# A change to a kernel

A Trainium2 kernel in Tile for eight cores. Each change is traced through the code before it is run; then its result is given, and at the end why.

## The inputs

From the reference program:

~~~python
kernel_name = 'mk_flamingo_gated_d2_seqx_r8_06e8e5'
~~~

The reference program's inputs, by name, type and shape, before any split over the cores:

~~~text
x: bfloat16 [32, 128, 128]
ctx_1024: bfloat16 [32, 128, 128]
g_xattn: bfloat16 [2]
g_ffn: bfloat16 [2]
L0_xattn_Wq: bfloat16 [128, 128]
L0_xattn_bq: bfloat16 [128]
L0_xattn_Wk: bfloat16 [128, 128]
L0_xattn_bk: bfloat16 [128]
L0_xattn_Wv: bfloat16 [128, 128]
L0_xattn_bv: bfloat16 [128]
L0_xattn_Wo: bfloat16 [128, 128]
L0_xattn_bo: bfloat16 [128]
L0_ffn_Wg: bfloat16 [128, 8]
L0_ffn_W1: bfloat16 [8, 128, 256]
L0_ffn_W2: bfloat16 [8, 256, 128]
L1_xattn_Wq: bfloat16 [128, 128]
L1_xattn_Wkv: bfloat16 [128, 256]
L1_ffn_gate_w: bfloat16 [8, 128]
L1_ffn_w1: bfloat16 [8, 128, 512]
L1_ffn_b1: bfloat16 [8, 512]
L1_ffn_w2: bfloat16 [8, 512, 128]
L1_ffn_b2: bfloat16 [8, 128]
~~~

## The kernel

This version passes the check below. Parts that the changes do not touch are left out, as marked.

~~~python
import numpy as np
import ml_dtypes
import concourse.bass as bass
import concourse.tile as tile
from concourse import mybir
from concourse.kernels.custom_comms.mesh import (
    tile_mesh_allgather_device,
    tile_mesh_alltoall_device,
)
BF = mybir.dt.bfloat16
F16 = mybir.dt.float16
F32 = mybir.dt.float32
I32 = mybir.dt.int32
U32 = mybir.dt.uint32
ACT = mybir.ActivationFunctionType
ALU = mybir.AluOpType
AX = mybir.AxisListType
NB = 4
P = 128
H = 16
E = 8
CAP = 512
KEY_SHIFT = 10
STEPS = (61200, 3600, 212, 13, 1, 0)
NS = len(STEPS) - 1
SAFE = 60.0
EXP_SET = "natural_log_exp_and_others"
USE_IF = True
IF_ENGINES = (mybir.EngineType.PE, mybir.EngineType.DVE, mybir.EngineType.Activation)
Y0_DVE = (6, 7)
DG_POOL = (3, 6)
SPLIT = 2
TOK_GROUPS = ((0, 2), (2, 4))
GROUPS = [list(range(8))]
def input_shard_spec():
    return {"x": (("core_a", "core_b", "hbm"), None, None),
            "ctx_1024": (("core_a", "core_b", "hbm"), None, None)}
def _consts():
    p = np.arange(P)
# ... lines 40 to 58 left out
    def pack(d, dt):
        off, cols, o = {}, [], 0
        for k, v in d.items():
            v = np.asarray(v, np.float64)
            off[k] = (o, o + v.shape[1])
            o += v.shape[1]
            cols.append(v)
        return np.ascontiguousarray(np.concatenate(cols, 1).astype(dt)), off
    return pack(a, ml_dtypes.bfloat16), pack(b, ml_dtypes.bfloat16), pack(f, np.float32)
def kernel(tc, ins, outs):
# ... lines 69 to 75 left out
    with st:
# ... lines 77 to 79 left out
        ps_s = st.enter_context(tc.psum_pool(name="ps_s", bufs=2))
        ps_a = st.enter_context(tc.psum_pool(name="ps_a", bufs=4))
        def T(shape, dt, name):
            return cp.tile(shape, dt, name=name)
        def W(shape, dt, name, bufs=2):
            return wk.tile(shape, dt, name=name, bufs=bufs)
        def PS(shape, dt, name):
            return ps_a.tile(shape, dt, name=name, tag="a")
        def BS(b):
            return slice(b * P, (b + 1) * P)
        ct = [T(s, F32 if i == 2 else BF, f"ct{i}") for i, (_, s, _) in enumerate(consts)]
        def C(i, k):
            o = consts[i][2][k]
            return ct[i][:, o[0]:o[1]]
# ... lines 94 to 102 left out
        wq1p = T([P, 2, 2, 64], BF, "wq1p")
# ... lines 104 to 137 left out
        gw_sb = T([E, P], BF, "gw_sb")
        nc.sync.dma_start(out=gw_sb[:], in_=ins["L1_ffn_gate_w"][:, :])
        b2_sb = T([E, P], BF, "b2_sb")
        nc.sync.dma_start(out=b2_sb[:], in_=ins["L1_ffn_b2"][:, :])
        w1_1 = T([P, E, 512], BF, "w1_1")
        nc.sync.dma_start(out=w1_1[:], in_=ins["L1_ffn_w1"][:, :, :].rearrange("e d f -> d e f"))
        w1_r = T([P, E, 512], BF, "w1_r")
        nc.sync.dma_start(out=w1_r[:], in_=ins["L1_ffn_w1"][:, P - 1:P, :].rearrange("e d f -> d e f").broadcast_to([P, E, 512]))
        w2_1 = T([P, E, 4, P], BF, "w2_1")
        nc.sync.dma_start(out=w2_1[:], in_=ins["L1_ffn_w2"][:, :, :].rearrange("e (p c) d -> p e c d", c=4))
        ident = C(0, "ident")
        ident32 = C(2, "ident32")
        ones_r = T([1, P], BF, "ones_r")
        nc.vector.memset(ones_r[:], 1.0)
        eps = T([P, 1], F32, "eps")
        nc.vector.memset(eps[:], 1e-5)
        eidx = T([P, NB, E], U32, "eidx")
        for e in range(E):
            nc.gpsimd.memset(eidx[:, :, e:e + 1], E - 1 - e)
        ident8 = T([P, P, E], BF, "ident8")
        nc.gpsimd.tensor_copy(ident8[:], ident.unsqueeze(2).to_broadcast([P, P, E]))
        mex = T([P, 2, P], BF, "mex")
        nc.gpsimd.memset(mex[:], 0.0)
        nc.gpsimd.tensor_tensor(w1_1[:], w1_1[:], w1_r[:], ALU.subtract)
        nc.sync.dma_start(out=w1_1[P - 1:P].rearrange("o e f -> o (e f)"), in_=ins["L1_ffn_b1"][:, :].rearrange("(o e) f -> o (e f)", o=1))
        xn_d = T([P, NB, P], BF, "xn_d")
        nc.gpsimd.memset(xn_d[:, :, P - 1:P], 1.0)
        class LN:
            def __init__(self, xs, name, raw=None):
                self.xs, self.raw, self.name = xs, raw, name
                self.mv = T([P, NB, 2], F32, "mv" + name)
                self.rstd = T([P, NB, 1], F32, "rstd" + name)
                self.xt = T([P, NB, P], BF, "xt" + name)
                self.xns, self.pl, self.st, self.nm, self.nb, self.ex = {}, {}, {}, {}, {}, {}
                if raw is not None:
                    self.pr = T([P, NB, E], F32, "pr" + name)
            def stats_only(self, b):
                stt = W([P, 6], F32, "stt", bufs=4)
                nc.vector.bn_stats(stt[:], self.xs[:, b, :])
                nc.vector.bn_aggr(self.mv[:, b, :], stt[:])
            def bn(self, b):
                self.st[b] = W([P, 6], F32, "stt", bufs=4)
                nc.vector.bn_stats(self.st[b][:], self.xs[:, b, :])
            def aggr(self, b):
                nc.vector.bn_aggr(self.mv[:, b, :], self.st[b][:])
            def stats(self, bs):
                for b in bs:
                    self.bn(b)
                for b in bs:
                    self.aggr(b)
            def rstds(self, r):
                nc.scalar.activation(self.rstd[:, r], self.mv[:, r, 1:2], ACT.Ln, bias=eps[:, 0:1])
                nc.scalar.activation(self.rstd[:, r], self.rstd[:, r], ACT.Exp, scale=-0.5)
            def negmax(self, r, pl):
                self.pl[r.start] = pl
                nm = W([P, r.stop - r.start, 1], F32, "nm")
                self.nm[r.start] = nm
                nc.vector.tensor_reduce(nm[:], pl, axis=AX.X, op=ALU.max, negate=True)
            def nbias(self, r):
                nb = W([P, r.stop - r.start, 1], F32, "nb")
                self.nb[r.start] = nb
                nc.vector.tensor_tensor(nb[:], self.nm[r.start][:], self.rstd[:, r], ALU.mult)
            def softmax_a(self, r):
                ex = W([P, r.stop - r.start, E], F32, "ex")
                self.ex[r.start] = ex
                for b in range(r.start, r.stop):
                    i = b - r.start
                    nc.scalar.activation(ex[:, i], self.pl[r.start][:, i], ACT.Exp, bias=self.nb[r.start][:, i], scale=self.rstd[:, b])
            def softmax_b(self, r):
                n = r.stop - r.start
                ex = self.ex[r.start]
                rs = W([P, n, 1], F32, "rs")
                nc.vector.tensor_reduce(rs[:], ex[:], axis=AX.X, op=ALU.add)
                yield
                nc.vector.reciprocal(rs[:], rs[:])
                yield
                nc.vector.tensor_tensor(self.pr[:, r], ex[:], rs[:].to_broadcast([P, n, E]), ALU.mult)
            def xn(self, b):
                self.xns[b] = W([P, P], BF, "xn", bufs=4)
                nc.vector.tensor_scalar(self.xns[b][:], self.xs[:, b, :], self.mv[:, b, 0:1], self.rstd[:, b, :], ALU.subtract, ALU.mult)
            def xn_t(self, b, pt):
                nc.tensor.transpose(pt, self.xns[b][:], ident)
        def kproj(wkp, bias, hf, kb):
            pk = PS([P, 512], F32, "pk")
            nc.tensor.matmul(pk[:], lhsT=wkp[:, hf].rearrange("p s r -> p (s r)"), rhs=ctxT[:], start=True, stop=True)
            nc.scalar.activation(kb[:, hf, :], pk[:], ACT.Identity, bias=bias)
        def kmask(kt, hf, kb):
            for j in range(4):
                nc.vector.tensor_scalar(kt[:, hf, j, :], kb[:, hf, :], C(2, "mask")[:, j:j + 1], None, ALU.mult)
        def vproj(wv, v):
            pv = PS([P, NB, P], F32, "pv")
            for b in range(NB):
                nc.tensor.matmul(pv[:, b, :], lhsT=ctxT[:, BS(b)], rhs=wv, start=True, stop=True)
            return lambda: nc.vector.tensor_copy(v[:].rearrange("p b h e -> p (b h) e")[:, :, 0:8], pv[:].rearrange("p b (h e) -> p (b h) e", e=8))
        vs = [T([P, NB, H, 9], BF, f"v{i}") for i in range(2)]
        for v in vs:
            nc.gpsimd.memset(v[:, :, :, 8:9], 1.0)
        def sqmax_a(src, name, pn, now=True):
            sq = W([P, 2, 512], BF, "sq")
            for hf in range(2):
                nc.gpsimd.tensor_tensor(sq[:, hf], src[:, hf], src[:, hf], ALU.mult)
            for hf in range(2):
                for b in range(NB):
                    nc.tensor.matmul(pn[:, hf * NB + b, :], lhsT=sq[:, hf, BS(b)], rhs=C(1, "hsel"), start=True, stop=True)
            mm = T([P, 1], F32, "sqm" + name)
            def rest():
                nc.vector.tensor_reduce(mm[:], pn.rearrange("p a h -> p (a h)"), axis=AX.X, op=ALU.max)
                return mm
            return rest() if now else rest
        def sqmax_b(mm, name, pm, now=True):
            nc.tensor.transpose(pm, mm[:], ident32)
            mx = T([1, 1], F32, "sqx" + name)
            def rest():
                nc.vector.tensor_reduce(mx[:], pm, axis=AX.X, op=ALU.max)
                return mx
            return rest() if now else rest
        class Attn:
            def __init__(self, ln, wqp, bq, kt, v, scale, name):
                self.ln, self.wqp, self.bq, self.kt, self.v, self.scale = ln, wqp, bq, kt, v, scale
                self.qt = T([P, 2, 512], BF, "qt" + name)
                self.flag = T([1, 1], I32, "flag" + name)
                self.name = name
                self.sT, self.pT, self.bankA, self.o = {}, {}, {}, {}
            def q(self, b, pq):
                for hf in range(2):
                    nc.tensor.matmul(pq[:, hf, :], lhsT=self.wqp[:, hf].rearrange("p s r -> p (s r)"), rhs=self.ln.xt[:, b, :], start=True, stop=True)
                nc.scalar.activation(self.qt[:, :, BS(b)], pq, ACT.Copy)
            def q_all(self, hf):
                pq = PS([P, 512], F32, "pqa")
                nc.tensor.matmul(pq[:], lhsT=self.wqp[:, hf].rearrange("p s r -> p (s r)"), rhs=self.ln.xt[:].rearrange("p b t -> p (b t)"), start=True, stop=True)
                nc.scalar.activation(self.qt[:, hf, :], pq[:], ACT.Identity, bias=self.bq[:, hf:hf + 1])
            def check(self, qmx, kmx):
                ok = W([1, 1], F32, "ok")
                nc.vector.tensor_tensor(ok[:], qmx[:], kmx[:], ALU.mult)
                nc.vector.tensor_scalar(self.flag[:], ok[:], (SAFE / self.scale) ** 2, None, ALU.is_gt)
            def redo(self, b):
                qt, kt = self.qt, self.kt
                if True:
                    for hf in range(2):
                        for s in range(2):
                            rs = slice(64 * s, 64 * s + 32)
                            sm = PS([P, 4, P], F32, "sm")
                            nc.tensor.matmul(sm[:], lhsT=qt[rs, hf, BS(b)], rhs=kt[rs, hf, :, BS(b)], start=True, stop=True)
                            nc.vector.tensor_reduce(mex[:, hf, 64 * s + 32:64 * s + 36], sm[:], axis=AX.X, op=ALU.max, negate=True)
                    pm = PS([P, 2, P], BF, "pm")
                    for hf in range(2):
                        nc.tensor.transpose(pm[:, hf, :], mex[:, hf, :], ident)
                    for s in range(2):
                        nc.vector.tensor_copy(qt[64 * s + 32:64 * s + 36, :, BS(b)], pm[64 * s + 32:64 * s + 36, :, :])
                for u in (2 * b, 2 * b + 1):
                    self.S(u)
                    self.exp(u)
                    self.av(u)
            def S(self, u):
                b, hf = u // 2, u % 2
                sT = ps_s.tile([P, 2, 4, P], F32, name="sT", tag="s")
                self.sT[u] = sT
                for j in range(4):
                    for s in range(2):
                        rs = slice(64 * s, 64 * s + 64)
                        nc.tensor.matmul(sT[:, s, j, :], lhsT=self.kt[rs, hf, j, BS(b)], rhs=self.qt[rs, hf, BS(b)], start=True, stop=True)
            def exp(self, u):
                pT = W([P, 8, P], BF, "pT", bufs=3)
                self.pT[u] = pT
                nc.scalar.activation(pT[:], self.sT[u][:].rearrange("p s j q -> p (s j) q"), ACT.Exp, scale=self.scale)
            def av(self, u):
                b, hf = u // 2, u % 2
                if u % 4 == 0:
                    self.bankA[b // 2] = PS([P, 512], F32, "bankA")
                po = self.bankA[b // 2][:, 0:288].rearrange("p (b h e) -> p b h e", b=2, h=H)
                for h in range(8):
                    nc.tensor.matmul(po[:, b % 2, hf * 8 + h, :], lhsT=self.pT[u][:, h, :], rhs=self.v[:, b, hf * 8 + h, :], start=True, stop=True)
            def norm(self, g):
                po = self.bankA[g][:, 0:288].rearrange("p (h e) -> p h e", e=9)
                rc = W([P, 2 * H, 1], F32, "rc")
                nc.vector.reciprocal(rc[:], po[:, :, 8:9])
                o = W([P, 2 * H, 8], BF if self.name == "0" else F32, "o" + self.name)
                nc.vector.tensor_tensor(o[:], po[:, :, 0:8], rc[:].to_broadcast([P, 2 * H, 8]), ALU.mult)
                self.o[g] = o[:].rearrange("p (b h) e -> p b (h e)", b=2)
        def tiebroken(pr, name):
            k = T([P, NB, E], F32, "tb" + name)
            nc.vector.tensor_scalar(k[:].bitcast(U32), pr[:].bitcast(U32), 0xFFFFFFF8, None, ALU.bitwise_and)
            nc.vector.tensor_tensor(k[:].bitcast(U32), k[:].bitcast(U32), eidx[:], ALU.bitwise_or)
            return k
        lnA = LN(x_sb, "a")
        lnA.stats(range(NB))
        lnA.rstds(slice(0, NB))
        pc = PS([P, NB, P], BF, "ptc")
        for b in range(NB):
            nc.tensor.transpose(pc[:, b, :], ctx_sb[:, b, :], ident)
# ... lines 328 to 360 left out
        tg = T([P, 4], F32, "tg")
        x1 = T([P, NB, P], F32, "x1")
        lnB = LN(x1, "b", raw=True)
# ... lines 364 to 370 left out
        fs = {}
        def hilo(src, hi, lo, name, p=P, scale=1.0):
            f = T([p, E], F32, name)
            nc.vector.tensor_scalar(f[:], src, scale, None, ALU.mult)
            yield
            nc.vector.tensor_copy(hi, f[:])
            yield
            nc.vector.tensor_tensor(lo, f[:], hi, ALU.subtract)
        def both(*gens):
            gens = list(gens)
            while gens:
                gens = [g for g in gens if next(g, gens) is None]
# ... lines 383 to 413 left out
        oTs, bankB = {}, {}
        R = lambda g: slice(2 * g, 2 * g + 2)
        pb3 = lambda ap: ap.rearrange("p (b d) -> p b d", b=2)
        def c_ot(g):
            pot = pb3(at0.bankA[g][:, 288:416].bitcast(BF))
            for i in range(2):
                nc.tensor.transpose(pot[:, i], at0.o[g][:, i], ident)
            oTs[g] = W([P, 2, P], BF, "oT")
            nc.vector.tensor_copy(oTs[g][:], pot)
        def c_px(g):
            bankB[g] = PS([P, 512], F32, "bankB")
            px = bankB[g][:, 0:272].rearrange("p (b d) -> p b d", b=2)
            for i in range(2):
                nc.tensor.matmul(px[:, i], lhsT=ones_r[:], rhs=bo2[:, 0:136], start=True, stop=False)
                nc.tensor.matmul(px[:, i, 128:136], lhsT=ones_r[:], rhs=bo2[:, 136:144], start=False, stop=False)
                for k in range(2):
                    nc.tensor.matmul(px[:, i, 128:136], lhsT=xrT[:, 2 * g + i], rhs=wc[:, k], start=False, stop=False)
                nc.tensor.matmul(px[:, i, 128:136], lhsT=oTs[g][:, i], rhs=wom[:, 136:144], start=False, stop=False)
                nc.tensor.matmul(px[:, i], lhsT=oTs[g][:, i], rhs=wom[:, 0:136], start=False, stop=True)
        pxv = lambda g: bankB[g][:, 0:272].rearrange("p (b d) -> p b d", b=2)
        def c_x1(g):
            nc.vector.scalar_tensor_tensor(x1[:, R(g)], pxv(g)[:, :, 0:128], tg[:, 0:1], x_sb[:, R(g)], ALU.mult, ALU.add)
        def c_nm(g):
            lnB.negmax(R(g), pxv(g)[:, :, 128:136])
        def c_key(g):
            nc.vector.tensor_scalar(key_i[:, R(g)], pr0[:, R(g)].bitcast(U32), KEY_SHIFT, None, ALU.logical_shift_right)
            nc.vector.tensor_copy(k16[:, R(g)].rearrange("p b e w -> p (b e) w"), key_i[:, R(g)].rearrange("p b e -> p (b e)").unsqueeze(2).to_broadcast([P, 2 * E, 16]))
        def c_kt(g):
            for i in range(2):
                nc.tensor.transpose(at0.bankA[g][:, i * P:(i + 1) * P], k16[:, 2 * g + i].rearrange("p e w -> p (e w)"), ident32)
        def c_krep(g):
            nc.scalar.activation(krep[:, R(g)], pb3(at0.bankA[g][:, 0:256]), ACT.Copy)
        def c_xn(g):
            pt = pb3(bankB[g][:, 272:400].bitcast(BF))
            for i in range(2):
                lnB.xn(2 * g + i)
            for i in range(2):
                lnB.xn_t(2 * g + i, pt[:, i])
            nc.vector.tensor_copy(lnB.xt[:, R(g)], pt)
            nc.vector.tensor_copy(key[:, R(g)], key_i[:, R(g)])
        def check(at, kb, pa, pb_, kmx=None):
            q_m = sqmax_a(at.qt[:], "q" + at.name, pa[0])
            k_m = None if kb is None else sqmax_a(kb[:], "k" + at.name, pa[1])
            yield
            q_x = sqmax_b(q_m, "q" + at.name, pb_[0])
            if kb is not None:
                kmx = sqmax_b(k_m, "k" + at.name, pb_[1])
            yield
            at.check(q_x, kmx)
# ... lines 463 to 483 left out
        kt1 = T([P, 2, 4, 512], BF, "kt1")
        kb1 = T([P, 2, 512], BF, "kb1")
        pk1 = ps_s.tile([P, 2, 512], F32, name="pk1", tag="s")
        for hf in range(2):
# ... lines 488 to 499 left out
        pv1 = ps_s.tile([P, 2, 512], F32, name="pv1", tag="s")
# ... lines 501 to 503 left out
        c8 = lambda ap: ap.rearrange("p (a h) -> p a h", h=8)
# ... lines 505 to 527 left out
        for _ in lnB.softmax_b(R(1)):
# ... lines 529 to 535 left out
        def fallback0(g):
# ... lines 537 to 541 left out
            c_x1(g)
            lnB.stats(range(2 * g, 2 * g + 2))
            c_nm(g)
            lnB.rstds(R(g))
            lnB.nbias(R(g))
            lnB.softmax_a(R(g))
            for _ in lnB.softmax_b(R(g)):
                pass
            c_key(g)
            c_kt(g)
            c_krep(g)
            c_xn(g)
        if USE_IF:
            f0 = nc.values_load(at0.flag[:], engines=IF_ENGINES, min_val=0, max_val=1)
            for g in range(2):
# ... lines 557 to 560 left out
        y0 = T([P, E, NB, P], BF, "y0")
        xtB = lnB.xt[:].rearrange("p b t -> p (b t)")
        hT0, py0 = {}, {}
        def ffn0_up(e):
            pu = ps_s.tile([P, 2, 512], F32, name="pu", tag="s")
            for c in range(2):
                nc.tensor.matmul(pu[:, c, :], lhsT=w1_0[:, e, :].rearrange("p (f c) -> p c f", c=2)[:, c, :], rhs=xtB, start=True, stop=True)
            hT0[e] = W([P, 2, 512], BF, "hT0", bufs=3)
            nc.scalar.activation(hT0[e][:], pu[:], ACT.Gelu)
        def ffn0_down(e, evac=True):
            py0[e] = PS([P, NB, P], F32, "py")
            for b in range(NB):
                for c in range(2):
                    nc.tensor.matmul(py0[e][:, b, :], lhsT=hT0[e][:, c, BS(b)], rhs=w2_0[:, e, c, :], start=c == 0, stop=c == 1)
            if evac or e not in Y0_DVE:
                ffn0_evac(e, True)
        def ffn0_evac(e, early=False):
            if e in Y0_DVE:
                early or nc.vector.tensor_copy(y0[:, e], py0[e][:])
            elif early:
                nc.scalar.activation(y0[:, e], py0[e][:], ACT.Copy)
        tb0 = tiebroken(pr0, "0")
        prg = T([P, NB, E], F32, "prg")
        nc.vector.tensor_scalar(prg[:], pr0[:], tg[:, 2:3], None, ALU.mult)
        kmask(kt1, 0, kb1)
        kmask(kt1, 1, kb1)
        thr = C(2, "thr0")
        junk = T([P, 512], BF, "junk")
        jk = T([P, 17], F32, "jk")
        mask16 = C(1, "mask16")
        pre = C(2, "pre0")
        ffn0_up(0)
        ffn0_up(1)
        for i in range(NS):
            cnt = T([P, 1], F16, f"cnt{i}")
            nc.vector.tensor_scalar(junk[:], kall[:], thr, 0.0, ALU.is_ge, ALU.add, accum_out=cnt[:])
            pct = PS([P, 16], F32, "pct")
            nc.tensor.matmul(pct[:], lhsT=cnt[:].to_broadcast([P, P]), rhs=mask16, start=True, stop=True)
            d = T([P, 1], F32, f"d{i}")
            nc.vector.tensor_scalar(jk[:, 0:16], pct[:], CAP - 0.5, 0.0, ALU.is_ge, ALU.add, accum_out=d[:])
            nthr = T([P, 1], F32, f"thr{i + 1}")
            nc.vector.scalar_tensor_tensor(nthr[:], d[:], float(STEPS[i]), pre, ALU.mult, ALU.add)
            if i + 1 < NS:
                npre = T([P, 1], F32, f"pre{i + 1}")
                nc.vector.tensor_tensor(npre[:], nthr[:], C(2, "dw")[:, i + 1:i + 2], ALU.add)
                pre = npre[:]
            thr = nthr[:]
            ffn0_down(i)
            if i + 2 < E:
                ffn0_up(i + 2)
        tall = T([P, 8, 1], F32, "tall")
        tile_mesh_allgather_device(tc, tall[:], thr, "R p f -> S p R f", replica_groups=GROUPS)
        gsum = T([E, 1], F32, "gsum")
        nc.vector.tensor_reduce(gsum[:], gw_sb[:], axis=AX.X, op=ALU.add)
        nc.vector.tensor_scalar(gsum[:], gsum[:], 1.0 / P, None, ALU.mult)
        gwc = T([E, P], F32, "gwc")
        nc.vector.tensor_scalar(gwc[:], gw_sb[:], gsum[:], None, ALU.subtract)
        pg = PS([P, E], F32, "pg")
        nc.tensor.transpose(pg[:], gwc[:], ident32[0:E, 0:E])
        lnD_raw = T([P, E], F32, "gwT")
        nc.vector.tensor_copy(lnD_raw[:], pg[:])
        for e in range(NS, E):
            ffn0_down(e, evac=False)
            if e + 2 < E:
                ffn0_up(e + 2)
        nc.scalar.preload_act_table_set(EXP_SET)
        pn1 = PS([P, 64], F32, "pn1")
        km1 = sqmax_a(kb1[:], "k1", pn1[:].rearrange("p (a h) -> p a h", h=8))
        pm1 = PS([1, P], F32, "pm1")
        kmx1 = sqmax_b(km1, "k1", pm1[:])
        sel = T([P, NB, E], F32, "sel")
        nc.vector.tensor_tensor(sel[:], key[:], tall[:].rearrange("p e o -> p o e").to_broadcast([P, NB, E]), ALU.is_ge)
        val = T([P, NB, E], F32, "val")
        nc.vector.scalar_tensor_tensor(val[:], sel[:], 2.0 ** -60, tb0[:], ALU.add, ALU.mult)
        best = T([P, NB, 1], F32, "best")
        nc.vector.tensor_reduce(best[:], val[:], axis=AX.X, op=ALU.max)
        for e in range(NS, E):
            ffn0_evac(e)
        gate = T([P, NB, E], BF, "gate0")
        def gate_b(b):
            nc.vector.scalar_tensor_tensor(gate[:, b], val[:, b], best[:, b], prg[:, b], ALU.is_equal, ALU.mult)
        x2 = T([P, NB, P], F32, "x2")
        lnC = LN(x2, "c")
        x3 = T([P, NB, P], F32, "x3")
        at1 = Attn(lnC, wq1p, None, kt1, vs[1], 128 ** -0.5, "1")
        pbank, pqs, dgs = {}, {}, {}
        pzs = {}
        def p0_dve(b):
            gate_b(b)
            dgs[b] = W([P, P, E], BF, "dg8")
            nc.vector.tensor_tensor(dgs[b][:], ident8[:], gate[:, b:b + 1, :].to_broadcast([P, P, E]), ALU.mult)
        def p0_pe(b, i=0):
            if i == 0:
                pbank[b] = PS([P, 512], F32, "pbank")
            else:
                pbank[b] = pbank[b - 1]
            pzs[b] = pbank[b][:, i * P:(i + 1) * P]
            for e in range(E):
                nc.tensor.matmul(pzs[b], lhsT=dgs[b][:, :, e], rhs=y0[:, e, b, :], start=e == 0, stop=e == E - 1)
        def p1(b0, b1):
            nc.vector.tensor_tensor(x2[:, b0:b1], pbank[b0][:, 0:(b1 - b0) * P].rearrange("p (b d) -> p b d", b=b1 - b0), x1[:, b0:b1], ALU.add)
            lnC.stats(range(b0, b1))
        def p_t(b0, b1):
            n = b1 - b0
            pt = pbank[b0][:, 256:256 + 64 * n].bitcast(BF).rearrange("p (b d) -> p b d", b=n)
            for b in range(b0, b1):
                lnC.xn(b)
                lnC.xn_t(b, pt[:, b - b0])
            nc.vector.tensor_copy(lnC.xt[:, b0:b1], pt)
        def p_q(b0, b1):
            n = b1 - b0
            pq = PS([P, 2, n * P], F32, "pq")
            for hf in range(2):
                nc.tensor.matmul(pq[:, hf], lhsT=wq1p[:, hf].rearrange("p s r -> p (s r)"), rhs=lnC.xt[:, b0:b1].rearrange("p b t -> p (b t)"), start=True, stop=True)
            nc.scalar.activation(at1.qt[:, :, b0 * P:b1 * P], pq[:], ACT.Copy)
        lnD = LN(x3, "d", raw=True)
        pr1 = lnD.pr
        xrs = {}
        def d_x3(g):
            at1.norm(g)
            nc.vector.scalar_tensor_tensor(x3[:, R(g)], at1.o[g], tg[:, 1:2], x2[:, R(g)], ALU.mult, ALU.add)
            bankB[g] = PS([P, 512], F32, "bankB")
            for i in range(2):
                nc.tensor.transpose(bankB[g][:, i * P:(i + 1) * P], x3[:, 2 * g + i, :], ident32)
            lnD.stats(range(2 * g, 2 * g + 2))
        def d_raw(g):
            xrs[g] = W([P, 2, P], F32, "xr")
            nc.scalar.activation(xrs[g][:], pb3(bankB[g][:, 0:256]), ACT.Copy)
        def d_lg(g):
            lg = bankB[g][:, 256:272].rearrange("p (b e) -> p b e", b=2)
            for i in range(2):
                nc.tensor.matmul(lg[:, i], lhsT=xrs[g][:, i], rhs=lnD_raw[:], start=True, stop=True)
            lnD.negmax(R(g), lg)
        def d_xn(g):
            pt = pb3(bankB[g][:, 272:400].bitcast(BF))
            for i in range(2):
                b = 2 * g + i
                nc.vector.tensor_scalar(xn_d[:, b, 0:P - 1], x3[:, b, 0:P - 1], lnD.mv[:, b, 0:1], lnD.rstd[:, b, :], ALU.subtract, ALU.mult)
                nc.tensor.transpose(pt[:, i], xn_d[:, b, :], ident)
            nc.vector.tensor_copy(lnD.xt[:, R(g)], pt)
        p0_dve(0)
        p0_pe(0)
        p0_dve(1)
        p0_pe(1)
        p1(0, 1)
        lnC.rstds(slice(0, 1))
        p0_dve(2)
        p0_pe(2)
        p_t(0, 1)
        p_q(0, 1)
        p1(1, 2)
        lnC.rstds(slice(1, 2))
        at1.S(0)
        p0_dve(3)
        p0_pe(3, 1)
        at1.S(1)
        at1.exp(0)
        p_t(1, 2)
        p_q(1, 2)
        p1(2, 4)
        at1.exp(1)
        at1.S(2)
        at1.av(0)
        lnC.rstds(slice(2, 4))
        at1.exp(2)
        at1.S(3)
        at1.av(1)
        p_t(2, 4)
        at1.exp(3)
        p_q(2, 4)
        at1.av(2)
        at1.S(4)
        at1.exp(4)
        at1.av(3)
        at1.S(5)
        at1.exp(5)
        d_x3(0)
        at1.av(4)
        at1.S(6)
        at1.exp(6)
        at1.av(5)
        ck = check(at1, None, (c8(bankB[0][:, 400:464]),), (bankB[0][0:1, 272:400],), kmx1)
        at1.S(7)
        d_raw(0)
        lnD.rstds(R(0))
        at1.exp(7)
        at1.av(6)
        d_lg(0)
        lnD.nbias(R(0))
        lnD.softmax_a(R(0))
        at1.av(7)
        next(ck)
        d_x3(1)
        for _ in lnD.softmax_b(R(0)):
            pass
        next(ck)
        d_raw(1)
        lnD.rstds(R(1))
        next(ck, None)
        d_xn(0)
        d_lg(1)
        lnD.nbias(R(1))
        lnD.softmax_a(R(1))
        d_xn(1)
        for _ in lnD.softmax_b(R(1)):
            pass
        def fallback1(g):
            for b in (2 * g, 2 * g + 1):
                at1.redo(b)
            d_x3(g)
            d_raw(g)
            lnD.rstds(R(g))
            d_lg(g)
            lnD.nbias(R(g))
            lnD.softmax_a(R(g))
            for _ in lnD.softmax_b(R(g)):
                pass
            d_xn(g)
        if USE_IF:
            f1 = nc.values_load(at1.flag[:], engines=IF_ENGINES, min_val=0, max_val=1)
            for g in range(2):
                with tc.If(f1 == 1, preferred_fallthrough_block=False):
                    fallback1(g)
        xtD = lnD.xt[:].rearrange("p b t -> p (b t)")
        def gate_weights():
            tb1 = tiebroken(pr1, "1")
            m1 = T([P, NB, 1], F32, "t1")
            nc.vector.tensor_reduce(m1[:], tb1[:], axis=AX.X, op=ALU.max)
            k2 = T([P, NB, E], F32, "k2")
            nc.vector.tensor_tensor(k2[:], tb1[:], m1[:].to_broadcast([P, NB, E]), ALU.is_lt)
            nc.vector.tensor_tensor(k2[:], k2[:], tb1[:], ALU.mult)
            m2 = T([P, NB, 1], F32, "t2")
            nc.vector.tensor_reduce(m2[:], k2[:], axis=AX.X, op=ALU.max)
            g1 = T([P, NB, E], F32, "g1")
            nc.vector.tensor_tensor(g1[:], tb1[:], m2[:].to_broadcast([P, NB, E]), ALU.is_ge)
            nc.vector.tensor_tensor(g1[:], g1[:], pr1[:], ALU.mult)
            sm = T([P, NB, 1], F32, "t3")
            nc.vector.tensor_reduce(sm[:], g1[:], axis=AX.X, op=ALU.add)
            nc.vector.tensor_scalar(sm[:], sm[:], 1e-9, None, ALU.add)
            nc.vector.reciprocal(sm[:], sm[:])
            nc.vector.tensor_scalar(sm[:], sm[:], tg[:, 3:4], None, ALU.mult)
            nc.vector.tensor_tensor(g1[:], g1[:], sm[:].to_broadcast([P, NB, E]), ALU.mult)
            nc.vector.tensor_copy(g1b[:], g1[:])
            return g1
        g1b = T([P, NB, E], BF, "g1b")
        def bias2():
            pgt = PS([E, NB, P], BF, "pgt")
            for b in range(NB):
                nc.tensor.transpose(pgt[:, b, :], g1b[:, b, :], ident)
            g1T = T([E, NB, P], BF, "g1T")
            nc.vector.tensor_copy(g1T[:], pgt[:])
            pb2 = PS([P, NB, P], F32, "pb2")
            for b in range(NB):
                nc.tensor.matmul(pb2[:, b, :], lhsT=g1T[:, b, :], rhs=b2_sb[:], start=True, stop=True)
            nc.vector.tensor_tensor(x4[:], pb2[:], x3[:], ALU.add)
        x4 = T([P, NB, P], F32, "x4")
        hT1, up_done = {}, {}
        mine = T([P, NB, P], BF, "mine")
        def up1(seg, cc):
            e, b0, b1 = seg
            n = (b1 - b0) * P
            if cc == 0:
                hT1[seg] = W([P, 4, 512], BF, "hT1", bufs=3)
            pu = ps_s.tile([P, 2, 512], F32, name="pu1", tag="s")
            for c2 in range(2):
                c = 2 * cc + c2
                nc.tensor.matmul(pu[:, c2, 0:n], lhsT=w1_1[:, e, :].rearrange("p (f c) -> p c f", c=4)[:, c, :], rhs=xtD[:, b0 * P:b1 * P], start=True, stop=True)
            nc.scalar.activation(hT1[seg][:, 2 * cc:2 * cc + 2, 0:n], pu[:, :, 0:n], ACT.Gelu)
        def down1(seg):
            e, b0, b1 = seg
            py = PS([P, b1 - b0, P], F32, "py1")
            for b in range(b0, b1):
                for c in range(4):
                    nc.tensor.matmul(py[:, b - b0, :], lhsT=hT1[seg][:, c, BS(b - b0)], rhs=w2_1[:, e, c, :], start=c == 0, stop=c == 3)
            for b in range(b0, b1):
                seen[b] += 1
                nc.vector.scalar_tensor_tensor(mine[:, b, :] if seen[b] == E else x4[:, b, :], py[:, b - b0, :], g1[:, b, e:e + 1],
                                               x4[:, b, :], ALU.mult, ALU.add)
            if seen[b0] == E:
                send(b0, b1)
        def send(b0, b1):
            n = (b1 - b0) * P
            every = T([P, 8, n], BF, f"every{b0}")
            tile_mesh_allgather_device(tc, every[:], mine[:, b0:b1].rearrange("p b d -> p (b d)"), "R p f -> S p R f", replica_groups=GROUPS)
            oview = out[:, :, :].rearrange("(r b) p d -> p b r d", r=8)
            eview = every[:].rearrange("p r (b d) -> p b r d", b=b1 - b0)
            for b in range(b0, b1):
                nc.sync.dma_start(out=oview[:, b], in_=eview[:, b - b0])
        seen = [0] * NB
        segs = [(e, 0, NB) for e in range(E - SPLIT)]
        segs += [(e, b0, b1) for b0, b1 in TOK_GROUPS for e in range(E - SPLIT, E)]
        items = [(seg, cc) for seg in segs for cc in range(2)]
        up1(*items[0])
        up1(*items[1])
        g1 = gate_weights()
        late = None
        for i, (seg, cc) in enumerate(items):
            if i and i + 1 < len(items):
                up1(*items[i + 1])
            if i == 1:
                bias2()
            if cc == 0 and late:
                down1(late)
            late = seg if cc else None
        down1(late)
~~~

## The check

Each version is built for the chip and then run in the instruction-level simulator with its race detector on. The run must end, and the outputs must be finite and agree with the reference within bounds. A version can fail by a data race, a semaphore race, a deadlock, NaN or inf, wrong values, a read of memory that it has not written, or a refusal by the build. The simulator fills memory that was never written with NaN and refuses most reads of bytes that still belong to an earlier tile. Tile gives a tile its slot at its first write; tiles of one tag take their slots in the order in which the code first writes them, while other ready work may be reordered; a deadlock over slots is found when the kernel is built.

## Change 1, to the kernel above

~~~diff
--- before.py
+++ after.py
@@ -27,7 +27,7 @@
 EXP_SET = "natural_log_exp_and_others"
 USE_IF = True
 IF_ENGINES = (mybir.EngineType.PE, mybir.EngineType.DVE, mybir.EngineType.Activation)
-Y0_DVE = (6, 7)
+Y0_DVE = (4, 5)
 DG_POOL = (3, 6)
 SPLIT = 2
 TOK_GROUPS = ((0, 2), (2, 4))
@@ -149,6 +149,8 @@
         ident32 = C(2, "ident32")
         ones_r = T([1, P], BF, "ones_r")
         nc.vector.memset(ones_r[:], 1.0)
+        mhalf = T([P, NB, 1], F32, "mhalf")
+        nc.gpsimd.memset(mhalf[:], -0.5)
         eps = T([P, 1], F32, "eps")
         nc.vector.memset(eps[:], 1e-5)
         eidx = T([P, NB, E], U32, "eidx")
@@ -185,7 +187,11 @@
                     self.bn(b)
                 for b in bs:
                     self.aggr(b)
-            def rstds(self, r):
+            def rstds(self, r, act=False):
+                if not act:
+                    nc.gpsimd.tensor_scalar(self.rstd[:, r], self.mv[:, r, 1:2], 1e-5, None, ALU.add)
+                    nc.gpsimd.tensor_tensor(self.rstd[:, r], self.rstd[:, r], mhalf[:, r], ALU.pow)
+                    return
                 nc.scalar.activation(self.rstd[:, r], self.mv[:, r, 1:2], ACT.Ln, bias=eps[:, 0:1])
                 nc.scalar.activation(self.rstd[:, r], self.rstd[:, r], ACT.Exp, scale=-0.5)
             def negmax(self, r, pl):
@@ -252,12 +258,13 @@
                 return mx
             return rest() if now else rest
         class Attn:
-            def __init__(self, ln, wqp, bq, kt, v, scale, name):
+            def __init__(self, ln, wqp, bq, kt, v, scale, name, split=False):
+                self.split = split
                 self.ln, self.wqp, self.bq, self.kt, self.v, self.scale = ln, wqp, bq, kt, v, scale
                 self.qt = T([P, 2, 512], BF, "qt" + name)
                 self.flag = T([1, 1], I32, "flag" + name)
                 self.name = name
-                self.sT, self.pT, self.bankA, self.o = {}, {}, {}, {}
+                self.sT, self.pT, self.bankA, self.o, self.banks = {}, {}, {}, {}, {}
             def q(self, b, pq):
                 for hf in range(2):
                     nc.tensor.matmul(pq[:, hf, :], lhsT=self.wqp[:, hf].rearrange("p s r -> p (s r)"), rhs=self.ln.xt[:, b, :], start=True, stop=True)
@@ -302,11 +309,18 @@
                 nc.scalar.activation(pT[:], self.sT[u][:].rearrange("p s j q -> p (s j) q"), ACT.Exp, scale=self.scale)
             def av(self, u):
                 b, hf = u // 2, u % 2
-                if u % 4 == 0:
-                    self.bankA[b // 2] = PS([P, 512], F32, "bankA")
-                po = self.bankA[b // 2][:, 0:288].rearrange("p (b h e) -> p b h e", b=2, h=H)
+                if u % 4 == 0 or (self.split and u == 6):
+                    self.alloc(b)
+                po = self.po(b)
                 for h in range(8):
-                    nc.tensor.matmul(po[:, b % 2, hf * 8 + h, :], lhsT=self.pT[u][:, h, :], rhs=self.v[:, b, hf * 8 + h, :], start=True, stop=True)
+                    nc.tensor.matmul(po[:, hf * 8 + h, :], lhsT=self.pT[u][:, h, :], rhs=self.v[:, b, hf * 8 + h, :], start=True, stop=True)
+            def alloc(self, b):
+                self.bankA[b // 2] = self.banks[b] = PS([P, 512], F32, "bankA")
+                if not self.split or b == 0:
+                    self.banks[b + 1] = self.banks[b]
+            def po(self, b):
+                i = 0 if self.split and b >= 2 else b % 2
+                return self.banks[b][:, 144 * i:144 * i + 144].rearrange("p (h e) -> p h e", e=9)
             def norm(self, g):
                 po = self.bankA[g][:, 0:288].rearrange("p (h e) -> p h e", e=9)
                 rc = W([P, 2 * H, 1], F32, "rc")
@@ -314,6 +328,13 @@
                 o = W([P, 2 * H, 8], BF if self.name == "0" else F32, "o" + self.name)
                 nc.vector.tensor_tensor(o[:], po[:, :, 0:8], rc[:].to_broadcast([P, 2 * H, 8]), ALU.mult)
                 self.o[g] = o[:].rearrange("p (b h) e -> p b (h e)", b=2)
+            def norm1(self, b):
+                po = self.po(b)
+                rc = W([P, H, 1], F32, "rc1")
+                nc.vector.reciprocal(rc[:], po[:, :, 8:9])
+                o = W([P, H, 8], F32, "o1b")
+                nc.vector.tensor_tensor(o[:], po[:, :, 0:8], rc[:].to_broadcast([P, H, 8]), ALU.mult)
+                return o[:].rearrange("p h e -> p (h e)")
         def tiebroken(pr, name):
             k = T([P, NB, E], F32, "tb" + name)
             nc.vector.tensor_scalar(k[:].bitcast(U32), pr[:].bitcast(U32), 0xFFFFFFF8, None, ALU.bitwise_and)
@@ -542,7 +563,7 @@
             c_x1(g)
             lnB.stats(range(2 * g, 2 * g + 2))
             c_nm(g)
-            lnB.rstds(R(g))
+            lnB.rstds(R(g), True)
             lnB.nbias(R(g))
             lnB.softmax_a(R(g))
             for _ in lnB.softmax_b(R(g)):
@@ -572,18 +593,32 @@
             for b in range(NB):
                 for c in range(2):
                     nc.tensor.matmul(py0[e][:, b, :], lhsT=hT0[e][:, c, BS(b)], rhs=w2_0[:, e, c, :], start=c == 0, stop=c == 1)
-            if evac or e not in Y0_DVE:
-                ffn0_evac(e, True)
-        def ffn0_evac(e, early=False):
+            if evac:
+                ffn0_evac(e)
+        def ffn0_evac(e):
             if e in Y0_DVE:
-                early or nc.vector.tensor_copy(y0[:, e], py0[e][:])
-            elif early:
+                nc.vector.tensor_copy(y0[:, e], py0[e][:])
+            else:
                 nc.scalar.activation(y0[:, e], py0[e][:], ACT.Copy)
         tb0 = tiebroken(pr0, "0")
         prg = T([P, NB, E], F32, "prg")
         nc.vector.tensor_scalar(prg[:], pr0[:], tg[:, 2:3], None, ALU.mult)
         kmask(kt1, 0, kb1)
         kmask(kt1, 1, kb1)
+        gsum = T([E, 1], F32, "gsum")
+        nc.vector.tensor_reduce(gsum[:], gw_sb[:], axis=AX.X, op=ALU.add)
+        pn1 = PS([P, 64], F32, "pn1")
+        km1 = sqmax_a(kb1[:], "k1", pn1[:].rearrange("p (a h) -> p a h", h=8))
+        nc.vector.tensor_scalar(gsum[:], gsum[:], 1.0 / P, None, ALU.mult)
+        pm1 = PS([1, P], F32, "pm1")
+        kmx1 = sqmax_b(km1, "k1", pm1[:], False)
+        gwc = T([E, P], F32, "gwc")
+        nc.vector.tensor_scalar(gwc[:], gw_sb[:], gsum[:], None, ALU.subtract)
+        kmx1 = kmx1()
+        pg = PS([P, E], F32, "pg")
+        nc.tensor.transpose(pg[:], gwc[:], ident32[0:E, 0:E])
+        lnD_raw = T([P, E], F32, "gwT")
+        nc.vector.tensor_copy(lnD_raw[:], pg[:])
         thr = C(2, "thr0")
         junk = T([P, 512], BF, "junk")
         jk = T([P, 17], F32, "jk")
@@ -605,50 +640,36 @@
                 nc.vector.tensor_tensor(npre[:], nthr[:], C(2, "dw")[:, i + 1:i + 2], ALU.add)
                 pre = npre[:]
             thr = nthr[:]
-            ffn0_down(i)
+            ffn0_down(i, evac=i not in Y0_DVE)
             if i + 2 < E:
                 ffn0_up(i + 2)
         tall = T([P, 8, 1], F32, "tall")
         tile_mesh_allgather_device(tc, tall[:], thr, "R p f -> S p R f", replica_groups=GROUPS)
-        gsum = T([E, 1], F32, "gsum")
-        nc.vector.tensor_reduce(gsum[:], gw_sb[:], axis=AX.X, op=ALU.add)
-        nc.vector.tensor_scalar(gsum[:], gsum[:], 1.0 / P, None, ALU.mult)
-        gwc = T([E, P], F32, "gwc")
-        nc.vector.tensor_scalar(gwc[:], gw_sb[:], gsum[:], None, ALU.subtract)
-        pg = PS([P, E], F32, "pg")
-        nc.tensor.transpose(pg[:], gwc[:], ident32[0:E, 0:E])
-        lnD_raw = T([P, E], F32, "gwT")
-        nc.vector.tensor_copy(lnD_raw[:], pg[:])
-        for e in range(NS, E):
-            ffn0_down(e, evac=False)
-            if e + 2 < E:
-                ffn0_up(e + 2)
-        nc.scalar.preload_act_table_set(EXP_SET)
-        pn1 = PS([P, 64], F32, "pn1")
-        km1 = sqmax_a(kb1[:], "k1", pn1[:].rearrange("p (a h) -> p a h", h=8))
-        pm1 = PS([1, P], F32, "pm1")
-        kmx1 = sqmax_b(km1, "k1", pm1[:])
+        ffn0_down(5, evac=False)
+        ffn0_up(7)
+        ffn0_evac(4)
         sel = T([P, NB, E], F32, "sel")
         nc.vector.tensor_tensor(sel[:], key[:], tall[:].rearrange("p e o -> p o e").to_broadcast([P, NB, E]), ALU.is_ge)
         val = T([P, NB, E], F32, "val")
         nc.vector.scalar_tensor_tensor(val[:], sel[:], 2.0 ** -60, tb0[:], ALU.add, ALU.mult)
         best = T([P, NB, 1], F32, "best")
         nc.vector.tensor_reduce(best[:], val[:], axis=AX.X, op=ALU.max)
-        for e in range(NS, E):
-            ffn0_evac(e)
+        ffn0_evac(5)
+        nc.vector.tensor_tensor(val[:], val[:], best[:].to_broadcast([P, NB, E]), ALU.is_equal)
+        ffn0_down(6)
         gate = T([P, NB, E], BF, "gate0")
-        def gate_b(b):
-            nc.vector.scalar_tensor_tensor(gate[:, b], val[:, b], best[:, b], prg[:, b], ALU.is_equal, ALU.mult)
+        nc.vector.tensor_tensor(gate[:], val[:], prg[:], ALU.mult)
+        ffn0_down(7)
+        nc.scalar.preload_act_table_set(EXP_SET)
         x2 = T([P, NB, P], F32, "x2")
         lnC = LN(x2, "c")
         x3 = T([P, NB, P], F32, "x3")
-        at1 = Attn(lnC, wq1p, None, kt1, vs[1], 128 ** -0.5, "1")
+        at1 = Attn(lnC, wq1p, None, kt1, vs[1], 128 ** -0.5, "1", split=True)
         pbank, pqs, dgs = {}, {}, {}
         pzs = {}
         def p0_dve(b):
-            gate_b(b)
-            dgs[b] = W([P, P, E], BF, "dg8")
-            nc.vector.tensor_tensor(dgs[b][:], ident8[:], gate[:, b:b + 1, :].to_broadcast([P, P, E]), ALU.mult)
+            dgs[b] = W([P, P, E], BF, "dg8", bufs=4)
+            (nc.gpsimd if b == 3 else nc.vector).tensor_tensor(dgs[b][:], ident8[:], gate[:, b:b + 1, :].to_broadcast([P, P, E]), ALU.mult)
         def p0_pe(b, i=0):
             if i == 0:
                 pbank[b] = PS([P, 512], F32, "pbank")
@@ -667,22 +688,33 @@
                 lnC.xn(b)
                 lnC.xn_t(b, pt[:, b - b0])
             nc.vector.tensor_copy(lnC.xt[:, b0:b1], pt)
-        def p_q(b0, b1):
+        def p_q(b0, b1, dve=True):
             n = b1 - b0
             pq = PS([P, 2, n * P], F32, "pq")
             for hf in range(2):
                 nc.tensor.matmul(pq[:, hf], lhsT=wq1p[:, hf].rearrange("p s r -> p (s r)"), rhs=lnC.xt[:, b0:b1].rearrange("p b t -> p (b t)"), start=True, stop=True)
-            nc.scalar.activation(at1.qt[:, :, b0 * P:b1 * P], pq[:], ACT.Copy)
+            if dve:
+                nc.vector.tensor_copy(at1.qt[:, :, b0 * P:b1 * P], pq[:])
+            else:
+                nc.scalar.activation(at1.qt[:, :, b0 * P:b1 * P], pq[:], ACT.Copy)
         lnD = LN(x3, "d", raw=True)
         pr1 = lnD.pr
         xrs = {}
         def d_x3(g):
             at1.norm(g)
             nc.vector.scalar_tensor_tensor(x3[:, R(g)], at1.o[g], tg[:, 1:2], x2[:, R(g)], ALU.mult, ALU.add)
-            bankB[g] = PS([P, 512], F32, "bankB")
-            for i in range(2):
-                nc.tensor.transpose(bankB[g][:, i * P:(i + 1) * P], x3[:, 2 * g + i, :], ident32)
             lnD.stats(range(2 * g, 2 * g + 2))
+        def d_x3b(b):
+            o = at1.norm1(b)
+            nc.vector.scalar_tensor_tensor(x3[:, b], o, tg[:, 1:2], x2[:, b], ALU.mult, ALU.add)
+            lnD.stats(range(b, b + 1))
+        def d_tr(g, bs):
+            if g not in bankB1:
+                bankB1[g] = PS([P, 512], F32, "bankB")
+            bankB[g] = bankB1[g]
+            for b in bs:
+                nc.tensor.transpose(bankB[g][:, (b % 2) * P:(b % 2 + 1) * P], x3[:, b, :], ident32)
+        bankB1 = {}
         def d_raw(g):
             xrs[g] = W([P, 2, P], F32, "xr")
             nc.scalar.activation(xrs[g][:], pb3(bankB[g][:, 0:256]), ACT.Copy)
@@ -691,7 +723,7 @@
             for i in range(2):
                 nc.tensor.matmul(lg[:, i], lhsT=xrs[g][:, i], rhs=lnD_raw[:], start=True, stop=True)
             lnD.negmax(R(g), lg)
-        def d_xn(g):
+        def d_xn(g, evac=True):
             pt = pb3(bankB[g][:, 272:400].bitcast(BF))
             for i in range(2):
                 b = 2 * g + i
@@ -702,74 +734,73 @@
         p0_pe(0)
         p0_dve(1)
         p0_pe(1)
+        p0_dve(3)
+        p0_dve(2)
         p1(0, 1)
         lnC.rstds(slice(0, 1))
-        p0_dve(2)
         p0_pe(2)
-        p_t(0, 1)
-        p_q(0, 1)
         p1(1, 2)
         lnC.rstds(slice(1, 2))
+        p_t(0, 1)
+        p_q(0, 1, dve=False)
+        p0_pe(3, 1)
         at1.S(0)
-        p0_dve(3)
-        p0_pe(3, 1)
+        at1.alloc(0)
+        p_t(1, 2)
+        at1.exp(0)
         at1.S(1)
-        at1.exp(0)
-        p_t(1, 2)
         p_q(1, 2)
         p1(2, 4)
+        lnC.rstds(slice(2, 4))
         at1.exp(1)
         at1.S(2)
         at1.av(0)
-        lnC.rstds(slice(2, 4))
+        p_t(2, 4)
         at1.exp(2)
+        p_q(2, 4)
         at1.S(3)
         at1.av(1)
-        p_t(2, 4)
         at1.exp(3)
-        p_q(2, 4)
+        at1.S(4)
         at1.av(2)
-        at1.S(4)
         at1.exp(4)
+        at1.S(5)
         at1.av(3)
-        at1.S(5)
         at1.exp(5)
         d_x3(0)
+        lnD.rstds(R(0))
+        at1.S(6)
         at1.av(4)
-        at1.S(6)
         at1.exp(6)
+        d_tr(0, (0, 1))
+        d_raw(0)
+        d_xn(0)
+        at1.S(7)
         at1.av(5)
-        ck = check(at1, None, (c8(bankB[0][:, 400:464]),), (bankB[0][0:1, 272:400],), kmx1)
-        at1.S(7)
-        d_raw(0)
-        lnD.rstds(R(0))
         at1.exp(7)
-        at1.av(6)
         d_lg(0)
         lnD.nbias(R(0))
         lnD.softmax_a(R(0))
-        at1.av(7)
+        ck = check(at1, None, (c8(bankB[0][:, 400:464]),), (bankB[0][0:1, 272:400],), kmx1)
         next(ck)
-        d_x3(1)
+        d_x3b(2)
+        next(ck)
+        at1.av(6)
+        next(ck, None)
         for _ in lnD.softmax_b(R(0)):
             pass
-        next(ck)
-        d_raw(1)
-        lnD.rstds(R(1))
-        next(ck, None)
-        d_xn(0)
-        d_lg(1)
-        lnD.nbias(R(1))
-        lnD.softmax_a(R(1))
-        d_xn(1)
-        for _ in lnD.softmax_b(R(1)):
-            pass
+        at1.av(7)
         def fallback1(g):
             for b in (2 * g, 2 * g + 1):
                 at1.redo(b)
-            d_x3(g)
+            if g == 0:
+                d_x3(0)
+            else:
+                d_x3b(2)
+                d_x3b(3)
+            lnD.rstds(R(g), True)
+            d_tr(g, (2 * g, 2 * g + 1))
             d_raw(g)
-            lnD.rstds(R(g))
             d_lg(g)
             lnD.nbias(R(g))
             lnD.softmax_a(R(g))
@@ -778,9 +809,21 @@
             d_xn(g)
         if USE_IF:
             f1 = nc.values_load(at1.flag[:], engines=IF_ENGINES, min_val=0, max_val=1)
-            for g in range(2):
-                with tc.If(f1 == 1, preferred_fallthrough_block=False):
-                    fallback1(g)
+            with tc.If(f1 == 1, preferred_fallthrough_block=False):
+                fallback1(0)
+        d_x3b(3)
+        lnD.rstds(R(1))
+        d_tr(1, (2, 3))
+        d_raw(1)
+        d_xn(1)
+        d_lg(1)
+        lnD.nbias(R(1))
+        lnD.softmax_a(R(1))
+        for _ in lnD.softmax_b(R(1)):
+            pass
+        if USE_IF:
+            with tc.If(f1 == 1, preferred_fallthrough_block=False):
+                fallback1(1)
         xtD = lnD.xt[:].rearrange("p b t -> p (b t)")
         def gate_weights():
             tb1 = tiebroken(pr1, "1")
@@ -816,16 +859,14 @@
         x4 = T([P, NB, P], F32, "x4")
         hT1, up_done = {}, {}
         mine = T([P, NB, P], BF, "mine")
-        def up1(seg, cc):
+        def up1(seg):
             e, b0, b1 = seg
             n = (b1 - b0) * P
-            if cc == 0:
-                hT1[seg] = W([P, 4, 512], BF, "hT1", bufs=3)
-            pu = ps_s.tile([P, 2, 512], F32, name="pu1", tag="s")
-            for c2 in range(2):
-                c = 2 * cc + c2
-                nc.tensor.matmul(pu[:, c2, 0:n], lhsT=w1_1[:, e, :].rearrange("p (f c) -> p c f", c=4)[:, c, :], rhs=xtD[:, b0 * P:b1 * P], start=True, stop=True)
-            nc.scalar.activation(hT1[seg][:, 2 * cc:2 * cc + 2, 0:n], pu[:, :, 0:n], ACT.Gelu)
+            hT1[seg] = W([P, 4, 256], BF, "hT1", bufs=4)
+            pu = ps_s.tile([P, 4, 256], F32, name="pu1", tag="s")
+            for c in range(4):
+                nc.tensor.matmul(pu[:, c, 0:n], lhsT=w1_1[:, e, :].rearrange("p (f c) -> p c f", c=4)[:, c, :], rhs=xtD[:, b0 * P:b1 * P], start=True, stop=True)
+            nc.scalar.activation(hT1[seg][:, :, 0:n], pu[:, :, 0:n], ACT.Gelu)
         def down1(seg):
             e, b0, b1 = seg
             py = PS([P, b1 - b0, P], F32, "py1")
@@ -847,19 +888,14 @@
             for b in range(b0, b1):
                 nc.sync.dma_start(out=oview[:, b], in_=eview[:, b - b0])
         seen = [0] * NB
-        segs = [(e, 0, NB) for e in range(E - SPLIT)]
-        segs += [(e, b0, b1) for b0, b1 in TOK_GROUPS for e in range(E - SPLIT, E)]
-        items = [(seg, cc) for seg in segs for cc in range(2)]
-        up1(*items[0])
-        up1(*items[1])
+        items = [(e, 0, 2) for e in range(E)] + [(e, 2, 4) for e in range(E - SPLIT)]
+        items += [(e, b, b + 1) for b in (2, 3) for e in range(E - SPLIT, E)]
+        up1(items[0])
+        up1(items[1])
         g1 = gate_weights()
-        late = None
-        for i, (seg, cc) in enumerate(items):
-            if i and i + 1 < len(items):
-                up1(*items[i + 1])
+        for i in range(1, len(items) + 1):
+            if i + 1 < len(items):
+                up1(items[i + 1])
             if i == 1:
                 bias2()
-            if cc == 0 and late:
-                down1(late)
-            late = seg if cc else None
-        down1(late)
+            down1(items[i - 1])
~~~

### Trace

1. Hunks in order.
- `Y0_DVE` moves to experts 4 and 5.
- New SBUF tile `mhalf` [P,4,1] F32.
- `rstds` runs on GpSimd (add, then pow) unless `act`.
- `Attn` gains `split`, `banks`, `alloc`, `po` and `norm1`; tag "a" may give three `bankA` tiles for `at1`.
- `fallback0` passes `True` to `rstds`.
- `ffn0_evac` is simplified; `gsum`, `pn1`, `pm1`, `pg` move before the threshold loop.
- `gate` is made for all blocks at once; `dg8` gets 4 buffers, and block 3 is built on GpSimd.
- `p_q` evacuates on DVE except the first; `d_x3` is split into `d_x3`, `d_x3b`, `d_tr`.
- The layer-1 schedule is reordered, and `fallback1(1)` goes after group 1's work.
- `up1` uses [P,4,256] tiles, `hT1` has 4 buffers, and the last two blocks are sent separately.

2. Is the new `rstds` legal and fed? `mhalf` is filled by `nc.gpsimd.memset(mhalf[:], -0.5)` before `lnA`. For `slice(2, 4)` the operands are `rstd[:, 2:4]`, `mv[:, 2:4, 1:2]` and `mhalf[:, 2:4]`, all [P,2,1] F32 in SBUF, so the ban on GpSimd touching PSUM is not met. The value is (var+1e-5)^-0.5, the same as exp(-0.5 ln). Both instructions use the same partitions, so each core reads its own writes. Whether the builder takes `pow` in a Pool `tensor_tensor` is not stated by the Trainium skill; this stays a residual risk.

3. Does GpSimd land inside an `If` whose `IF_ENGINES` are PE, DVE and Activation? `fallback0` calls `lnB.rstds(R(g), True)` and `fallback1` calls `lnD.rstds(R(g), True)`, so the ACT branch is taken. `d_x3`, `d_x3b`, `d_tr`, `d_raw`, `d_lg`, `d_xn` and `redo` hold no `nc.gpsimd`. Part of `fallback0` is left out. Printed lines close it.

4. `alloc` for `at0` (split False): u=0 sets `banks[0]` and `banks[1]`, u=4 sets 2 and 3. `po(3)` has i=1, columns 144:288, and `norm` reads 0:288 as before. For `at1`: u=0 covers blocks 0 and 1; u=4 gives `banks[2]`, u=6 gives `banks[3]`, each with i=0. `norm1` reads 144 columns, all written by two `av` calls (16 heads × 9). The explicit `at1.alloc(0)` makes a tile that `av(0)` replaces through `u % 4 == 0`; it is never written, so it takes no slot.

5. FFN0 evacuation. Trips i=0 to 3 evacuate on ACT; i=4 has `evac=False`. Then come `ffn0_down(5, evac=False)`, `ffn0_up(7)`, `ffn0_evac(4)`, later `ffn0_evac(5)`, with `ffn0_down(6)` and `(7)` on ACT. All eight `y0[:, e]` are written before `p0_pe(0)`. On tag "a", py4 and py5 leave two slots for py6 and py7; DVE's evac(4) stands ahead of `sel`, and evac(5) also waits for the gather. The `hT0` buffer for e=7 follows `down(4)`. No cycle.

6. Moved block: `kb1` is already read by `kmask` above it, and `gw_sb` is loaded at the start. `pn1`, `pm1`, `pg` each have a reader soon after. `kmx1 = kmx1()` turns the closure into a tile before `check` uses it.

7. Gate: `val` becomes (val == best) in place, then `gate = val * prg`; `best` was reduced from the old `val` beforehand. This equals the old fused form. Block 3's `dg8` on GpSimd multiplies SBUF bf16 operands, which is legal.

8. Tag "a" in layer 1, by first write: pbank0, pbank1, pbank2, pq01, pq12, bankA0, pq24, bankA2, bankB0, bankA3.
- pbank0 is freed by `p_t(0, 1)`, pbank1 by `p_t(1, 2)`. At bankA0 the holders are pbank2 and pq12, so a slot exists; pq24 follows `p_t(2, 4)`'s reads.
- bankA2 comes after bankA0, which `d_x3(0)` reads; bankB0 and bankA3 make at most four.
- In `fallback1(0)`, bankB0 and bankA3 are held, plus a new bankA0, leaving one slot for `sm` and `pm`. Each `sm` is reduced before the next is needed, so it fits.
- In `fallback1(1)`: bankB1, new bankA2, new bankA3 and one free slot. Fits.

9. Tag "s" and `pT`: S(u) needs exp(u-2); the order S(2) after exp(1), S(7) after exp(6) keeps two slots enough. `pT` has 3: exp(7) needs av(4), which is ahead. PE's S(7) stands behind `d_xn(0)`'s transposes, which need DVE and `rstds(R(0))`, and those need only av(3). No cycle. S(4) follows `p_q(2, 4)`, so `qt` is present.

10. bankB0 columns: transposes 0:256, `lg` 256:272, `pt` 272:400, check 400:464 and then row 0 of 272:400. `d_xn(0)` copies `pt` out before `next(ck)` overwrites it, and Tile orders same-tile accesses. Clearing written bits leaves data, by the Trainium skill's PSUM page, and the groups here are single matmuls. `next` runs three times: squares, maximum, flag. The flag is written before `values_load`.

11. Does tracing `fallback1(0)` corrupt later Python state? It rebinds `banks[0]`, `banks[1]`, `bankA[0]` and `o[0]`; `d_x3b(3)` reads `banks[3]`, untouched. `d_tr(0)` reuses `bankB1[0]`. `d_tr(1)` follows `d_x3b(2)` and `d_x3b(3)`, and `rstds(R(1))` follows both statistics. Closed.

12. FFN1: `pu` [P,4,256] F32 is 4 KiB, two banks; chunk c lies at byte 1024c, so no matmul crosses a bank. `hT1` [P,4,256] serves `BS(b - b0)` with b-b0 of 0 or 1. Items number 8+6+4=18. The loop runs i=1 to 18: `up1(items[2])` first, `up1(items[17])` at i=16, `down1(items[17])` at i=18. `bias2` writes `x4` before `down1(items[0])`. Each `seen[b]` reaches 8: sends (0,2), (2,3), (3,4), with tiles `every0`, `every2`, `every3` of 4+2+2 KiB, the same sum as before. One more gather is made; its internals are not printed.

13. Space: `dg8` grows 4 KiB, `hT1` falls from 12 to 8 KiB, `o1b` adds 1 KiB, the rest is tiny. Growth is small and the total cannot be formed.

14. Weighing: no fault was found. The riskiest new access is `fallback1(0)` rewriting bankB0 while bankA3 waits, closed by the four-slot count and by `banks[3]` staying bound. What remains is builder acceptance of Pool `pow` and the unused `alloc(0)` tile. The forecast is that the version should pass.

Verdict before the run: it passes the check (chance of passing: 77 in 100).

### Result

The version deadlocked.

~~~text
concourse.bass_interp.DeadlockException: Deadlock detected!
Tile sm_1551 (needed by I-1550, BassTileConditionalBlock from kernel.py::812) is waiting for a slot of tag 'a' of pool 'ps_a' (bufs=4); only 2 of that tag's slots are held (by bankA_1514, bankB_1452), but this control-flow block can't start until as many are free as its body uses.
If the tiles on a line above must be live at the same time, raise bufs= for their tag or give some of them another tag.
Core 0, ins I-1698, InstReciprocal from kernel.py::334 deadlocked waiting for instruction I-1550, BassTileConditionalBlock from kernel.py::812 to start in instruction I-1698
Core 0, ins I-1700, InstTensorTensor from kernel.py::336 deadlocked waiting for instruction I-1698, InstReciprocal from kernel.py::334 to complete in instruction I-1700
Core 0, ins I-1701, InstTensorScalarPtr from kernel.py::709 deadlocked waiting for instruction I-1700, InstTensorTensor from kernel.py::336 to complete in instruction I-1701
Core 0, ins I-1703, InstBNStats from kernel.py::182 deadlocked waiting for instruction I-1701, InstTensorScalarPtr from kernel.py::709 to complete in instruction I-1703
Core 0, ins I-1703, InstBNStats from kernel.py::182 deadlocked waiting for instruction I-1670, InstBNStats from kernel.py::182 to start in instruction I-1703
Core 0, ins I-1704, InstBNStatsAggregate from kernel.py::184 deadlocked waiting for instruction I-1703, InstBNStats from kernel.py::182 to complete in instruction I-1704
Core 0, ins I-1705, InstTensorScalarPtr from kernel.py::192 deadlocked waiting for instruction I-1704, InstBNStatsAggregate from kernel.py::184 to complete in instruction I-1705
Core 0, ins I-1706, InstTensorTensor from kernel.py::193 deadlocked waiting for instruction I-1705, InstTensorScalarPtr from kernel.py::192 to complete in instruction I-1706
Core 0, ins I-1708, InstMatmult from kernel.py::716 deadlocked waiting for instruction I-1620, InstMatmult from kernel.py::291 to start in instruction I-1708
[cut]
~~~

## Trying a fix

The block at line 812 is `fallback1(0)`. It needs more free tag "a" slots than the two left by bankA_1514 and bankB_1452. `av(6)` allocates bankA_1514 for block 3, filled by `av(7)`; the change puts its reader `d_x3b(3)` after the `If`. The reciprocal I-1698 in `norm1` waits for I-1550 to start, and I-1550 waits for that bank. Step 8 counted sequential needs, not the whole body's reservation. bankB_1452 is held too, because `d_tr` inside the fallback reuses `bankB1[0]`. The message is cut. The repair must read bankA_1514 before the `If` and let `d_tr` take a fresh bank in either fallback, leaving all four slots free at both entries. Moving the reader keeps the bank count and the split schedule.

~~~diff
--- before.py
+++ after.py
@@ -791,5 +791,7 @@
             pass
         at1.av(7)
+        d_x3b(3)
         def fallback1(g):
+            bankB1.pop(g, None)
             for b in (2 * g, 2 * g + 1):
                 at1.redo(b)
@@ -812,5 +814,4 @@
             with tc.If(f1 == 1, preferred_fallthrough_block=False):
                 fallback1(0)
-        d_x3b(3)
         lnD.rstds(R(1))
         d_tr(1, (2, 3))
~~~

Block 3's bank is consumed before the first `If`, and neither fallback uses a bank from outside, so all four slots can be free at each entry. Within `fallback1(1)`, two `bankA` tiles leave two slots for `sm` and `pm`; `bankB` follows their last reads. The early statistics touch only block 3, which `fallback1(0)` leaves alone. No SBUF tile is added. A numerical or race fault hidden by the deadlock is the main remaining risk. Chance of passing: 82 in 100.

The patched version passed the check.

The run confirms that the cycle is gone; the patched version was not run on a chip. `bankA_1514`, which both `av(6)` and `av(7)` fill, is read before the `If`. What is given up is the change's placing of `d_x3b(3)` after `fallback1(0)`. "The repair must" claims too much: the move alone leaves three free, and the fresh bank was not tested apart. `fallback1(1)` gets the same `pop`, and no run shows whether it was needed there.

## Why change 1 failed

The rule that decides comes from the message: a conditional block "can't start until as many are free as its body uses". The body's number is not printed, but must exceed two.

Before the change, both blocks followed `d_x3(1)` and `d_xn(1)`, and no tag "a" tile had to survive entry.

The build stops while the instructions are being ordered, so no program exists and nothing reaches a chip.

The trace in hindsight. Step 8 went wrong: "leaving one slot for `sm` and `pm`. Each `sm` is reduced before the next is needed, so it fits." The two held slots were counted rightly. By rotation alone two slots would suffice, one for `bankA` and one for `sm` or `pm`, so only the entry rule refuses.

The printed order shows the trouble: `at1.av(7)`, then `tc.If`, then `d_x3b(3)`. Step 11 noted that `d_x3b(3)` reads `banks[3]`, but drew no slot consequence from it. Step 14 called the risk closed on that same rotation argument.

Step 8's "Fits" for `fallback1(1)` rests on the same rotation argument, with `bankB1[1]` held and two new `bankA` tiles needed; the patched version takes a fresh `bankB` there too, so the runs do not settle that count. Step 2's doubt about Pool `pow` is answered by the patched version, which keeps it and passes.

To carry over. When a change moves a conditional block between a pool tile's first write and its last read, count the slots still held at the block's entry. If the body uses none of the tiles that hold them, compare the free ones with what the body uses from that tag as a whole, not with what rotation inside the body would need. The number of tiles that the body makes is not the measure either: the patched `fallback1(0)` makes twelve of tag "a" (eight `sm`, two `pm`, a `bankA` and a `bankB`) and passes with four slots.
